# A change to a kernel

A Trainium2 kernel in raw Bass. Each change is traced through the code before it is run; then its result is given, and at the end why.

## The inputs

From the reference program:

~~~python
kernel_name = 'mk_xattn_seq_d2_seqx_r8_a01c1d'
~~~

The reference program's inputs, by name, type and shape:

~~~text
x: float32 [2, 512, 128]
ctx_768: float32 [2, 154, 96]
L0_xattn_Wq: float32 [128, 128]
L0_xattn_bq: float32 [128]
L0_xattn_Wk: float32 [96, 128]
L0_xattn_bk: float32 [128]
L0_xattn_Wv: float32 [96, 128]
L0_xattn_bv: float32 [128]
L0_xattn_Wo: float32 [128, 128]
L0_xattn_bo: float32 [128]
L0_xattn_ln_g: float32 [128]
L0_xattn_ln_b: float32 [128]
L0_xattn_W1: float32 [128, 512]
L0_xattn_b1: float32 [512]
L0_xattn_W2: float32 [512, 128]
L0_xattn_b2: float32 [128]
L1_xattn_Wq1: float32 [128, 1024]
L1_xattn_Wk1: float32 [128, 1024]
L1_xattn_Wv1: float32 [128, 1024]
L1_xattn_Wo1: float32 [1024, 128]
L1_xattn_bo1: float32 [128]
L1_xattn_Wq2: float32 [128, 1024]
L1_xattn_Wk2: float32 [96, 1024]
L1_xattn_Wv2: float32 [96, 1024]
L1_xattn_Wo2: float32 [1024, 128]
L1_xattn_bo2: float32 [128]
L1_xattn_Wp: float32 [128, 1024]
L1_xattn_bp: float32 [1024]
L1_xattn_Wf: float32 [512, 128]
L1_xattn_bf: float32 [128]
L1_xattn_g1: float32 [128]
L1_xattn_b1: float32 [128]
L1_xattn_g2: float32 [128]
L1_xattn_b2: float32 [128]
L1_xattn_g3: float32 [128]
L1_xattn_b3: float32 [128]
~~~

## The kernel

This version passes the check below. Parts that the changes do not touch are left out, as marked.

~~~python
from contextlib import ExitStack
import concourse.bass as bass
from concourse import mybir
P = 128
D = 128
B = 2
N = 512
NT = B * N // P
TB = N // P
C = 96
S = 154
SC = S // 2
H = 16
HD0 = D // H
HD = 64
# ... lines 16 to 18 left out
NPAIR = B * H // 2
PAIRS = H // 2
NQUAD = B * 4
# ... lines 22 to 25 left out
AX = mybir.AxisListType.X
COL = dict(bq0=0, bk0=4, nq0=8, nk0=9, ln_g=10, ln_b=11, b1=12, g1=16, c1=17, g2=18, c2=19, g3=20, c3=21, bp=22)
NCOL = 30
ROW = dict(bv0=0, bo0=1, b20=2, bo1=3, bo2=4, bf=5)
def build(nc, a, out):
    ctx = ExitStack()
    with ctx:
        def sb(name, shape, dt=F32):
            return ctx.enter_context(nc.sbuf_tensor(name, shape, dt))
        def sem(name):
            return ctx.enter_context(nc.semaphore(name))
        cols = sb("cols", [P, NCOL])
        rows = sb("rows", [P, len(ROW), D])
        ident = sb("ident", [P, P])
        ones = sb("ones", [P, HD])
        ctxT = sb("ctxT", [C, B * S])
        X = sb("X", [P, NT, D])
        O = sb("O", [P, NT, D])
        XC = sb("XC", [P, NT, D])
        xnT = sb("xnT", [P, B * N])
        Wq = sb("Wq", [D, INNER])
        Wk = sb("Wk", [D, INNER])
        Wv = sb("Wv", [D, INNER])
        Wo = sb("Wo", [P, PAIRS, D])
        w1 = sb("w1", [D, FF])
# ... lines 51 to 63 stand in the diff
        rstd = sb("rstd", [P, TB, 1])
        pvs = sb("pvs", [P, N])
        work = sb("work", [P, 2, N])
        lnv = sb("lnv", [P, TB, 1])
# ... lines 68 to 76 stand in the diff
        wk0 = Vflat[0:C, 2560:3072].rearrange("p (t n) -> p t n", t=4)
# ... lines 78 to 89 stand in the diff
        half_done = sem("half_done")
        split_done = sem("split_done")
        v0_done = sem("v0_done")
# ... lines 93 to 101 stand in the diff
        pv0_done = sem("pv0_done")
        rinv0_done = sem("rinv0_done")
        norm0_done = sem("norm0_done")
        class Phase:
            def __init__(self, name, rows_of_chunk, chunks):
                self.KC, self.NC = rows_of_chunk, chunks
                self.NK = rows_of_chunk * chunks
                self.units = chunks
                self.name = name
# ... lines 111 to 126 stand in the diff
        xc_done = [sem(f"xc_done{i}") for i in range(4)]
        t_done = [sem(f"t_done{i}") for i in range(4)]
        xn_done = [sem(f"xn_done{i}") for i in range(4)]
        o_read = [sem(f"o_read{i}") for i in range(3)]
# ... lines 131 to 148 left out
        units, freed = [], {}
        def unit(key, semaphore, count):
            freed[key] = (semaphore, count)
            units.append(key)
        for n in range(6):
            unit(("q0", n), full_done, n + 1)
        unit(("v0",), v0_ready, 1)
        for i in range(NQUAD):
            for j in range(4):
                unit(("s0", i, j), exp0_done, 4 * i + j + 1)
# ... lines 159 to 170 stand in the diff
        unit(("t", 0), xn_done[0], B)
        for n in range(B * 2):
            unit(("w1", n), gelu_done, 2 * (n + 1))
        unit(("w2",), w2_read, B)
        unit(("t", 1), xn_done[1], B)
        for t in range(NT):
            unit(("v", 0, t), (va_done if t % 2 == 0 else vd_done)[0], t // 2 + 1)
        pair_units(self_att)
        for t in range(4):
            unit(("v", 1, t), (va_done if t % 2 == 0 else vd_done)[1], t // 2 + 1)
        unit(("o", 1), o_read[1], B)
        unit(("t", 2), xn_done[2], B)
        pair_units(cross_att)
        unit(("o", 2), o_read[2], B)
        unit(("t", 3), xn_done[3], B)
        for n in range(B * 4):
            unit(("wp", n), glu_done, n + 1)
# ... lines 188 to 203 stand in the diff
            def load(key, dst, src):
                sp.dma_start(dst, src).then_inc(ld[key], 16)
            load("xT", xnT[:, :], a["xT"])
            load("wq0", wq0, a["wq0"])
            load("cols", cols[:, :], a["cols"])
            load("ctxT", ctxT[:, :], a["ctxT"])
            load("wk0", wk0, a["wk0"])
            load("wv0", wv0, a["wv0"])
# ... lines 212 to 217 stand in the diff
            load("wv1", Wv[:, :], a["wv1"])
            load("wq1", Wq[:, :], a["wq1"])
            load("wk1", Wk[:, :], a["wk1"])
            load("wo1", Wo[:, :, :], a["wo1"].rearrange("(j p) d -> p j d", p=P))
# ... lines 222 to 249 stand in the diff
                sp.dma_start(y[:, b], O[:, TB * b:TB * (b + 1), :]).then_inc(stored, 16)
            sp.wait_ge(stored, 16 * B)
        @block.gpsimd
        def _(pool):
            steps = [0]
            def link(ins):
                steps[0] += 1
                ins.then_inc(pool_step, 1)
# ... lines 258 to 280 stand in the diff
        @block.scalar
        def _(act):
            steps = [0]
            def link(ins):
                steps[0] += 1
                ins.then_inc(act_step, 1)
                act.wait_ge(act_step, steps[0])
            exp_ln = "natural_log_exp_and_others"
            act.preload_act_table_set(exp_ln)
            for n in range(6):
                act.wait_ge(full_done, n + 1)
# ... lines 292 to 298 stand in the diff
                    act.wait_ge(norm, k)
                return act.activation(pvs[:, :], PV[:, :], ACT.Copy, scale=-1.0)
            def invert(done):
                link(act.activation(work[:, 0, :], DEN[:, :], ACT.Ln))
                act.activation(work[:, 1, :], work[:, 0, :], ACT.Exp, scale=-1.0).then_inc(done, 1)
            for i in range(NQUAD + 1):
                for j in range(4 if i < NQUAD else 0):
                    act.wait_ge(st0_done, 4 * i + j + 1)
                    if i >= 2:
                        act.wait_ge(pv0_done, i - 1)
                    act.activation(PT0[0:SC, i % 2, j], bank(("s0", i, j))[0:SC, :, :], ACT.Exp).then_inc(exp0_done, 1)
# ... lines 310 to 312 left out
            def gain_bias(n, g, c):
                for b in range(B):
                    act.wait_ge(var_done[n], b + 1)
                    link(act.activation(lnv[:, :, :], mv[:, :, 1:2], ACT.Ln))
                    act.activation(rstd[:, :, :], lnv[:, :, :], ACT.Exp, scale=-0.5).then_inc(rs_done[n], 1)
                    scale_features(n, g, c, b)
            def scale_features(n, g, c, b):
                act.wait_ge(t_done[n], b + 1)
                act.activation(xnT[:, b * N:(b + 1) * N], bank(("t", n))[:, b, :], ACT.Identity,
                               scale=cols[:, g:g + 1], bias=cols[:, c:c + 1]).then_inc(xn_done[n], 1)
            def values(n, tiles, r):
                for t in range(0, tiles, 2):
# ... lines 325 to 364 stand in the diff
                b = n // 2
                for mm in range(2):
                    m = 2 * (n % 2) + mm
                    act.activation(AT[:, m, b * N:(b + 1) * N], bank(("w1", n))[:, mm, :], ACT.Gelu,
                                   bias=cols[:, COL["b1"] + m:COL["b1"] + m + 1]).then_inc(gelu_done, 1)
# ... lines 370 to 376 stand in the diff
            attention(cross_att)
            gain_bias(3, COL["g3"], COL["c3"])
            for n in range(B * 4):
                act.wait_ge(wp_done, n + 1)
# ... lines 381 to 383 left out
                act.activation(work[:, n % 2, :], bank(("wp", n))[:, 0, :], ACT.Gelu,
                               bias=cols[:, COL["bp"] + 4 + m:COL["bp"] + 5 + m]).then_inc(gate_done, 1)
        @block.vector
        def _(dve):
            steps, ring = [0], [0]
            def link(ins):
                steps[0] += 1
                ins.then_inc(dve_step, 1)
                dve.wait_ge(dve_step, steps[0])
            def row(name):
                return rows[:, ROW[name], :]
            dve.wait_ge(ld["cols"], 16)
            def full(n):
                dve.wait_ge(q0_done, n + 1)
                if n >= 2:
                    dve.wait_ge(half_done, n - 1)
                    dve.wait_ge(split_done, n - 1)
                if n < 4:
                    dve.tensor_scalar(full0[:, n % 2, :], bank(("q0", n))[:, :, :].rearrange("p b n -> p (b n)"),
                                      cols[:, COL["bq0"] + n:COL["bq0"] + n + 1], HD0 ** -0.5,
                                      ALU.add, ALU.mult).then_inc(full_done, 1)
                else:
                    for u in range(2):
                        t = 2 * (n - 4) + u
                        ins = dve.tensor_scalar(full0[:, n % 2, u * B * S:(u + 1) * B * S], bank(("q0", n))[:, u, 0:B * S],
                                                cols[:, COL["bk0"] + t:COL["bk0"] + t + 1], None, ALU.add)
                    ins.then_inc(full_done, 1)
            def split(n):
                dve.wait_ge(half_done, n + 1)
                if n < 4:
# ... lines 414 to 420 stand in the diff
                if n + 1 < 6:
                    full(n + 1)
                split(n)
            dve.wait_ge(v0_done, 1)
            dve.wait_ge(v0_zero, 1)
            dve.wait_ge(ld["rows"], 16)
            for c in range(4):
                ins = dve.tensor_tensor(V0[:, c, :, 0:HD0],
                                        bank(("v0",))[0:SC, 0, c * D:(c + 1) * D].rearrange("p (h e) -> p h e", h=H),
                                        row("bv0")[0:SC].rearrange("p (h e) -> p h e", h=H), ALU.add)
            ins.then_inc(v0_ready, 1)
            dve.wait_ge(ld["x"], 16)
            for t in range(NT):
                ins = dve.tensor_tensor(X[:, t, :], X[:, t, :], row("b20"), ALU.add)
            link(ins)
            def take():
# ... lines 437 to 443 stand in the diff
                                      take()[:, 0:2 * S].rearrange("p (h k) -> p h k", h=2), AX,
                                      ALU.max).then_inc(m_free, 1)
            for qt in range(TB):
                maxima0(0, qt)
            def negated(n):
                m = take()
                link(dve.tensor_scalar(mneg[0:n, 0, :], m[0:n, :], -1.0, None, ALU.mult))
                dve.scalar_tensor_tensor(mneg[0:n, 1, :], m[0:n, :], -1.0, mneg[0:n, 0, :].bitcast(F32),
                                         ALU.mult, ALU.subtract).then_inc(m_free, 1)
            def divide(dst, done):
                dve.tensor_tensor(pvs[:, :], pvs[:, :], work[:, 1, :], ALU.mult)
                link(dve.tensor_tensor(work[:, 0, :], DEN[:, :], work[:, 1, :], ALU.mult))
                dve.scalar_tensor_tensor(dst, work[:, 0, :], -2.0, pvs[:, :], ALU.add, ALU.mult).then_inc(done, 1)
# ... lines 457 to 467 left out
            def layernorm(n, src, b):
# ... lines 469 to 475 left out
                dve.tensor_scalar(v, v, EPS, None, ALU.add).then_inc(var_done[n], 1)
# ... lines 477 to 493 left out
            for b in range(B):
                dve.wait_ge(o_done[0], b + 1)
# ... lines 496 to 499 left out
            for b in range(B):
                dve.wait_ge(w2_done, b + 1)
                ins = dve.tensor_tensor(O[:, half(b), :], tiles(("w2",), b), O[:, half(b), :], ALU.add)
                ins.then_inc(w2_read, 1)
                dve.wait_ge(w2_read, b + 1)
                link(dve.tensor_tensor(X[:, half(b), :], O[:, half(b), :], X[:, half(b), :], ALU.add))
                layernorm(1, X, b)
            def values(n, tiles_, r):
                for t in range(1, tiles_, 2):
                    dve.wait_ge(v_done[n], t + 1)
                    dve.tensor_copy(V[0:r, t, :].rearrange("p (u n) -> p u n", u=2),
                                    bank(("v", n, t))[0:r]).then_inc(vd_done[n], 1)
# ... lines 512 to 550 stand in the diff
                ins.then_inc(o_read[n], 1)
                dve.wait_ge(o_read[n], b + 1)
                link(dve.tensor_tensor(X[:, half(b), :], O[:, half(b), :], X[:, half(b), :], ALU.add))
# ... lines 554 to 559 left out
            attention(cross_att)
            for b in range(B):
                residual(2, "bo2", b)
            for n in range(B * 4):
                b, m = n // 4, n % 4
                dve.wait_ge(gate_done, n + 1)
                dve.scalar_tensor_tensor(AT[:, m, b * N:(b + 1) * N], bank(("wp", n))[:, 1, :],
                                         cols[:, COL["bp"] + m:COL["bp"] + m + 1], work[:, n % 2, :],
                                         ALU.add, ALU.mult).then_inc(glu_done, 1)
            for b in range(B):
                dve.wait_ge(wf_done, b + 1)
                link(add_row(O, tiles(("wf",), b), "bf", b))
# ... lines 572 to 589 stand in the diff
                    if key not in seen:
                        seen.add(key)
                        pe.wait_ge(ld[key], 16)
            loaded("xT", "wq0")
            for n in range(4):
                u = claim(("q0", n))
                for b in range(B):
                    ins = pe.matmul(u[:, b, :], wq0[:, n, :], xnT[:, b * N:(b + 1) * N], start=True, stop=True)
                ins.then_inc(q0_done, 1)
            loaded("ctxT", "wk0", "wv0")
# ... lines 600 to 608 left out
            def scores_max0(b, qt):
                for hp in range(H // 2):
                    m = claim_m()
                    for v in range(2):
                        h = 2 * hp + v
                        g, t = h // 4, h % 4
                        q = slice(b * N + qt * P, b * N + (qt + 1) * P)
                        ins = pe.matmul(m[:, v * S:(v + 1) * S], Q0[32 * g:32 * g + 24, t, q],
                                        K0[32 * g:32 * g + 24, t, b * S:(b + 1) * S], start=True, stop=True)
# ... lines 618 to 626 stand in the diff
            pe.wait_ge(split_done, 6)
            for qt in range(TB):
                scores_max0(0, qt)
            turn_maxima(lambda qt: mx0[:, 0, qt, :], H)
            for i in range(NQUAD + 1):
                if i < NQUAD:
                    b, g = i // 4, i % 4
                    pe.wait_ge(mrow0, 16 * 8 * (b + 1))
                    for j in range(4):
                        u = claim(("s0", i, j))
# ... lines 637 to 644 left out
                if i >= 1:
# ... lines 646 to 658 left out
                    ins.then_inc(pv0_done, 1)
            def project_out(key, done, act_tiles, w, n, ready):
                u = claim(key)
                for b in range(B):
                    pe.wait_ge(*ready(b))
                    for t in range(TB):
                        for m in range(n):
                            ins = pe.matmul(u[:, b, t * P:(t + 1) * P], act_tiles[:, m, (TB * b + t) * P:(TB * b + t + 1) * P],
                                            w[:, m, :], start=(m == 0), stop=(m == n - 1))
                    ins.then_inc(done, 1)
            def turn(n):
# ... lines 670 to 689 left out
            def values(n, tiles, r, src, w, ready):
                for t in range(tiles):
                    ready(t)
                    u = claim(("v", n, t))
                    for v in range(2):
                        ins = pe.matmul(u[0:r, v, :], src[:, t * r:(t + 1) * r], w[:, v * N:(v + 1) * N], start=True, stop=True)
                    ins.then_inc(v_done[n], 1)
            def project(ph, i, wk, src):
                u = claim((ph.name, "proj", i))
                b, j = i // PAIRS, i % PAIRS
# ... lines 700 to 774 stand in the diff
            pe.wait_ge(va_done[1], 2)
# ... lines 776 to 782 stand in the diff
                pe.wait_ge(xn_done[3], b + 1)
                u = claim(("wp", n))
                pe.matmul(u[:, 0, :], wp[:, FF + m * P:FF + (m + 1) * P], xnT[:, b * N:(b + 1) * N], start=True, stop=True)
                pe.matmul(u[:, 1, :], wp[:, m * P:(m + 1) * P], xnT[:, b * N:(b + 1) * N],
                          start=True, stop=True).then_inc(wp_done, 1)
            project_out(("wf",), wf_done, AT, wf, 4, lambda b: (glu_done, 4 * (b + 1)))
def kernel(**inputs):
    import numpy as np
# ... lines 791 to 794 left out
    def bands(w):
        k = w.shape[0]
        heads = w.reshape(k, 4, 4, HD0)
# ... lines 798 to 802 left out
    cols = np.zeros((P, NCOL), x.dtype)
# ... lines 804 to 809 left out
    for key, name in (("ln_g", "L0_xattn_ln_g"), ("ln_b", "L0_xattn_ln_b"), ("g1", "L1_xattn_g1"), ("c1", "L1_xattn_b1"),
                      ("g2", "L1_xattn_g2"), ("c2", "L1_xattn_b2"), ("g3", "L1_xattn_g3"), ("c3", "L1_xattn_b3")):
# ... lines 812 to 814 left out
    rows = np.stack([get(n) for n in ("L0_xattn_bv", "L0_xattn_bo", "L0_xattn_b2", "L1_xattn_bo1", "L1_xattn_bo2", "L1_xattn_bf")])
    wo0 = np.zeros((4, 32, 4, D), x.dtype)
    wo0[:, 0:HD0] = get("L0_xattn_Wo").reshape(4, 4, HD0, D).transpose(1, 2, 0, 3)
    arrays = {
        "x": x, "xT": x.reshape(B * N, D).T, "ctxT": ctx.reshape(B * S, C).T,
        "wq0": bands(get("L0_xattn_Wq")), "wk0": bands(get("L0_xattn_Wk")), "wv0": get("L0_xattn_Wv"),
        "wo0": wo0.reshape(P, 4, D), "w1": get("L0_xattn_W1"), "w2": get("L0_xattn_W2"),
        "wq1": get("L1_xattn_Wq1"), "wk1": get("L1_xattn_Wk1"), "wv1": get("L1_xattn_Wv1"), "wo1": get("L1_xattn_Wo1"),
        "wq2": get("L1_xattn_Wq2"), "wk2": get("L1_xattn_Wk2"), "wv2": get("L1_xattn_Wv2"), "wo2": get("L1_xattn_Wo2"),
# ... lines 824 to 829 stand in the diff
        array = np.ascontiguousarray(array)
        feed[f"in_{name}"] = array
        args[name] = nc.dram_tensor(f"in_{name}", array.shape, mybir.dt.from_np(array.dtype), kind="ExternalInput").ap()
    out = nc.dram_tensor("out_y", (B, N, D), F32, kind="ExternalOutput").ap()
# ... lines 834 to 836 left out
~~~

## The check

Each version is built for the chip and then run in the instruction-level simulator with its race detector on. The run must end, and the outputs must be finite and agree with the reference within bounds. A version can fail by a data race, a semaphore race, a deadlock, NaN or inf, wrong values, a read of memory that it has not written, or a refusal by the build. The simulator fills memory that was never written with NaN and refuses most reads of bytes that still belong to an earlier tile.

## Change 1, to the kernel above

~~~diff
--- before.py
+++ after.py
@@ -51,13 +51,19 @@
         w2 = sb("w2", [P, 4, D])
         wp = sb("wp", [D, 2 * FF])
         wf = sb("wf", [P, 4, D])
-        R = sb("R", [P, 3, 4, 2, N], F32R)
+        R = sb("R", [P, 3, 2, 2, N], F32R)
         PT = sb("PT", [P, 2, 8, N])
         V = sb("V", [P, NT, INNER])
         AT = sb("AT", [P, 8, B * N])
-        psums = sb("psums", [P, 2, N])
+        psums = sb("psums", [P, 2, 2, N])
+        maxw = sb("maxw", [P, 2, TB, P])
+        mrows = sb("mrows", [P, 2, N], F32R)
+        onesr = sb("onesr", [P, P], F32R)
+        denw = sb("denw", [P, PAIRS, 32])
+        sel = sb("sel", [P, PAIRS, P], F32R)
+        recs = sb("recs", [HD, N])
+        recw = sb("recw", [P, N], F32R)
         mx0 = sb("mx0", [P, B, TB, H])
-        mx = sb("mx", [P, 2, TB, 2])
         mneg = sb("mneg", [H, 2, N], F32R)
         st6 = sb("st6", [P, TB, 6])
         mv = sb("mv", [P, TB, 2])
@@ -68,9 +74,10 @@
         Rflat = R[:, :, :, :, :].rearrange("p a b c n -> p (a b c n)")
         Q0 = Rflat[:, 0:4 * B * N].rearrange("p (t n) -> p t n", t=4)
         K0 = Rflat[:, 4096:4096 + 4 * B * S].rearrange("p (t n) -> p t n", t=4)
-        half0 = Rflat[:, 6144:8192].rearrange("p (u n) -> p u n", u=2)
         PTflat = PT[:, :, :, :].rearrange("p a b n -> p (a b n)")
         full0 = PTflat[:, 0:2048].rearrange("p (u n) -> p u n", u=2)
+        half0 = PTflat[:, 2048:4096].rearrange("p (u n) -> p u n", u=2)
+        selflat = psums[:, 0, :, :].rearrange("p h n -> p (h n)")
         Vflat = V[:, :, :].rearrange("p t n -> p (t n)")
         V0 = Vflat[0:SC, 0:2048].rearrange("p (c h e) -> p c h e", c=4, h=H)
         wq0 = Vflat[:, 2048:2560].rearrange("p (t n) -> p t n", t=4)
@@ -78,12 +85,12 @@
         wo0 = Vflat[:, 3072:3584].rearrange("p (t n) -> p t n", t=4)
         wv0 = Vflat[0:C, 3584:3712]
         PT0 = PT[:, :, :, :].rearrange("p a (j c) n -> p a j c n", c=2)
-        PT1 = PT[:, :, :, :].rearrange("p a (h c) n -> p a h c n", c=4)
+        PT1 = PT[:, :, :, :].rearrange("p a (c h) n -> p a c h n", h=2)
         ST = [ctx.enter_context(nc.psum_tensor(f"ST{i}", [P, 2, N], F32)) for i in range(2)]
         PV = ctx.enter_context(nc.psum_tensor("PV", [P, N], F32))
         DEN = ctx.enter_context(nc.psum_tensor("DEN", [P, N], F32))
         M = [ctx.enter_context(nc.psum_tensor(f"M{i}", [P, N], F32)) for i in range(2)]
-        ld = {k: sem(f"ld_{k}") for k in ("xT", "wq0", "wk0", "ctxT", "wv0", "cols", "rows", "x", "ident", "wo0",
+        ld = {k: sem(f"ld_{k}") for k in ("xT", "wq0", "wk0", "ctxT", "wv0", "cols", "rows", "x", "ident", "wo0", "sel",
                                           "w1", "w2", "wq1", "wk1", "wv1", "wo1", "wq2", "wk2", "wv2", "wo2", "wp", "wf")}
         q0_done = sem("q0_done")
         full_done = sem("full_done")
@@ -93,9 +100,11 @@
         v0_ready = sem("v0_ready")
         v0_zero = sem("v0_zero")
         ones_set = sem("ones_set")
-        kones_set = sem("kones_set")
+        consts_set = sem("consts_set")
         m_full = sem("m_full")
         m_free = sem("m_free")
+        t_full = sem("t_full")
+        mrow_set = sem("mrow_set")
         mrow0 = sem("mrow0")
         st0_done = sem("st0_done")
         exp0_done = sem("exp0_done")
@@ -111,16 +120,19 @@
                 self.proj = sem(f"{name}_proj")
                 self.hi = sem(f"{name}_hi")
                 self.lo = sem(f"{name}_lo")
-                self.mrow = sem(f"{name}_mrow")
                 self.st = sem(f"{name}_st")
                 self.exp = sem(f"{name}_exp")
                 self.sum = sem(f"{name}_sum")
                 self.pv = sem(f"{name}_pv")
                 self.pvs = sem(f"{name}_pvs")
-                self.rinv = sem(f"{name}_rinv")
                 self.den = sem(f"{name}_den")
+                self.rec = sem(f"{name}_rec")
+                self.rhi = sem(f"{name}_rhi")
+                self.rlo = sem(f"{name}_rlo")
+                self.bc = sem(f"{name}_bc")
                 self.norm = sem(f"{name}_norm")
-                self.smax = 2 * TB if chunks == 4 else TB
+            def spread(self, c):
+                return range(4 * c // self.units, 4 * (c + 1) // self.units)
         self_att = Phase("self", P, 4)
         cross_att = Phase("cross", SC, 2)
         o_done = [sem(f"o_done{i}") for i in range(3)]
@@ -159,12 +171,18 @@
         def pair_units(ph):
             order = [("proj", 0), ("proj", 1)]
             for i in range(NPAIR):
-                if i + 2 < NPAIR:
-                    order.append(("proj", i + 2))
-                order += [("st", i, n) for n in range(ph.units)]
+                for c in range(ph.units):
+                    order.append(("st", i, c))
+                    if i == 11:
+                        order += [("bc", 0, m) for m in ph.spread(c)]
+                    if c == 1 and i + 2 < NPAIR:
+                        order.append(("proj", i + 2))
+            order += [("bc", 1, m) for m in range(4)]
             for key in order:
                 if key[0] == "proj":
                     unit((ph.name,) + key, ph.lo, key[1] + 1)
+                elif key[0] == "bc":
+                    unit((ph.name,) + key, ph.norm, 4 * key[1] + key[2] + 1)
                 else:
                     unit((ph.name,) + key, ph.exp, key[1] * ph.units + key[2] + 1)
         unit(("o", 0), o_read[0], B)
@@ -188,16 +206,20 @@
         unit(("wf",), y_done, B)
         place = {key: n for n, key in enumerate(units)}
         per_b = TB * H // 2
-        turned = {("layer0", 0): per_b + 1, ("layer0", 1): 2 * per_b + 2}
+        turned0 = (per_b + 1, 2 * per_b + 2)
         uses = 2 * per_b + 2
+        max_bank, turn_bank = [n % 2 for n in range(uses)], []
         for ph in (self_att, cross_att):
+            ph.first_turn = len(turn_bank)
             for i in range(NPAIR):
-                uses += ph.smax + 1
-                turned[ph.name, i] = uses
+                max_bank += [(uses + n) % 2 for n in range(2 * ph.units)]
+                uses += 2 * ph.units
+                turn_bank.append(uses % 2)
+                uses += 1
         def bank(key):
             return ST[place[key] % 2]
-        def reg(i, kind):
-            return R[:, i % 3, ("AQ", "BQ", "AK", "BK").index(kind)]
+        def head(h):
+            return slice(HD * h, HD * (h + 1))
         block = ctx.enter_context(nc.Block())
         @block.sync
         def _(sp):
@@ -212,6 +234,7 @@
             load("rows", rows[:, :, :], a["rows"])
             load("ident", ident[:, :], a["ident"])
             load("wo0", wo0, a["wo0"])
+            load("sel", selflat, a["sel"])
             load("x", X[:, :, :], a["x"].rearrange("b (t p) d -> p (b t) d", p=P))
             load("w1", w1[:, :], a["w1"])
             load("w2", w2[:, :, :], a["w2"].rearrange("(m p) d -> p m d", p=P))
@@ -222,28 +245,17 @@
             load("wp", wp[:, :], a["wp"])
             load("wf", wf[:, :, :], a["wf"].rearrange("(m p) d -> p m d", p=P))
             for b in range(B):
-                sp.wait_ge(m_free, turned["layer0", b])
+                sp.wait_ge(m_free, turned0[b])
                 for part in range(2):
                     for g in range(4):
                         sp.dma_start(Q0[32 * g + 24 + part:32 * g + 25 + part, :, b * N:(b + 1) * N].bitcast(F32),
                                      mneg[4 * g:4 * g + 4, part, :].bitcast(F32)).then_inc(mrow0, 16)
-            def maxima_rows(ph):
-                for i in range(NPAIR):
-                    sp.wait_ge(m_free, turned[ph.name, i])
-                    if i >= 3:
-                        sp.wait_ge(ph.st, ph.units * (i - 2))
-                    for part in range(2):
-                        sp.dma_start(reg(i, "BQ")[HD + part:HD + part + 1, :, :].bitcast(F32),
-                                     mneg[0:2, part, :].bitcast(F32)).then_inc(ph.mrow, 16)
-            sp.wait_ge(kones_set, 1)
-            maxima_rows(self_att)
             sp.wait_ge(self_att.proj, NPAIR)
             load("wv2", Wv[0:C, :], a["wv2"])
             load("wq2", Wq[:, :], a["wq2"])
             load("wk2", Wk[0:C, :], a["wk2"])
             sp.wait_ge(o_done[1], B)
             load("wo2", Wo[:, :, :], a["wo2"].rearrange("(j p) d -> p j d", p=P))
-            maxima_rows(cross_att)
             y = out.rearrange("b (t p) d -> p b t d", p=P)
             for b in range(B):
                 sp.wait_ge(y_done, b + 1)
@@ -258,23 +270,27 @@
                 pool.wait_ge(pool_step, steps[0])
             pool.memset(ones[:, :], 1.0).then_inc(ones_set, 1)
             pool.memset(V0, 0.0).then_inc(v0_zero, 1)
-            pool.wait_ge(pv0_done, NQUAD)
-            for i in range(3):
-                pool.memset(reg(i, "BQ")[HD:P, :, :].bitcast(F32), 0.0)
-                link(pool.memset(reg(i, "BK")[HD:P, :, :].bitcast(F32), 0.0))
-                ins = pool.memset(reg(i, "BK")[HD:HD + 2, :, :].bitcast(F32), 1.0)
-            ins.then_inc(kones_set, 1)
+            pool.memset(onesr[:, :].bitcast(F32), 1.0)
+            pool.memset(maxw[:, :, :, :], 0.0)
+            link(pool.memset(denw[:, :, :], 0.0))
+            pool.memset(denw[:, 0, PAIRS:32], 1.0)
+            for j in range(PAIRS):
+                pool.memset(denw[:, j, j:j + 1], 1.0)
+            pool.wait_ge(ld["sel"], 16)
+            pool.tensor_copy(sel[:, :, :].rearrange("p j m -> p (j m)"), selflat).then_inc(consts_set, 1)
+            pool.wait_ge(consts_set, 1)
             def sums(ph):
                 for i in range(NPAIR):
-                    pool.wait_ge(ph.exp, ph.units * (i + 1))
-                    if i >= 1:
-                        pool.wait_ge(ph.den, i)
                     p = PT1[0:ph.KC, i % 2]
-                    s = psums[0:ph.KC, :, :]
-                    ins = pool.tensor_tensor(s, p[:, :, 0, :], p[:, :, 1, :], ALU.add)
+                    s = psums[0:ph.KC, i % 2]
+                    pool.wait_ge(ph.exp, ph.units * i + 2)
+                    if i >= 2:
+                        pool.wait_ge(ph.den, i - 1)
+                    ins = pool.tensor_tensor(s, p[:, 0], p[:, 1], ALU.add)
                     for c in range(2, ph.NC):
                         link(ins)
-                        ins = pool.tensor_tensor(s, s, p[:, :, c, :], ALU.add)
+                        pool.wait_ge(ph.exp, ph.units * i + c + 1)
+                        ins = pool.tensor_tensor(s, s, p[:, c], ALU.add)
                     ins.then_inc(ph.sum, 1)
             sums(self_att)
             sums(cross_att)
@@ -292,7 +308,7 @@
                 if n >= 2:
                     act.wait_ge(split_done, n - 1)
                 w = B * N if n < 4 else 2 * B * S
-                act.activation(half0[:, n % 2, 0:w], full0[:, n % 2, 0:w], ACT.Copy).then_inc(half_done, 1)
+                act.activation(half0[:, n % 2, 0:w].bitcast(F32R), full0[:, n % 2, 0:w], ACT.Copy).then_inc(half_done, 1)
             def copy_pv(pv, norm, k):
                 act.wait_ge(pv, k + 1)
                 if k >= 1:
@@ -325,40 +341,53 @@
                     act.wait_ge(v_done[n], t + 1)
                     act.activation(V[0:r, t, :].rearrange("p (u n) -> p u n", u=2), bank(("v", n, t))[0:r],
                                    ACT.Copy).then_inc(va_done[n], 1)
-            def halves(ph, i):
+            def leading(ph, i):
                 act.wait_ge(ph.proj, i + 1)
-                if i >= 3:
-                    act.wait_ge(ph.st, ph.units * (i - 2))
                 u = bank((ph.name, "proj", i))
-                for kind, r0, src, w, scale in (("AQ", 0, 0, N, HD ** -0.5), ("AK", 0, 1, ph.NK, 1.0),
-                                                ("BQ", 0, 0, N, HD ** -0.5), ("AK", HD, 1, ph.NK, 1.0)):
-                    for h in range(2):
-                        ins = act.activation(reg(i, kind)[r0:r0 + HD, h, 0:w], u[HD * h:HD * h + HD, src, 0:w],
-                                             ACT.Copy, scale=scale)
+                if ph.NK == N:
+                    ins = act.activation(R[:, i % 3, 0], u[:, :, :], ACT.Copy)
+                else:
+                    act.activation(R[:, i % 3, 0, 0], u[:, 0, :], ACT.Copy)
+                    ins = act.activation(R[:, i % 3, 0, 1, 0:ph.NK], u[:, 1, 0:ph.NK], ACT.Copy)
                 ins.then_inc(ph.hi, 1)
-            def exponentials(ph, i):
-                per = ph.units // 2
-                for n in range(ph.units):
-                    act.wait_ge(ph.st, ph.units * i + n + 1)
-                    if i >= 2:
-                        act.wait_ge(ph.pv, i - 1)
-                        act.wait_ge(ph.sum, i - 1)
-                    h, c = n // per, 2 * (n % per)
-                    act.activation(PT1[0:ph.KC, i % 2, h, c:c + 2, :], bank((ph.name, "st", i, n))[0:ph.KC, :, :],
-                                   ACT.Exp).then_inc(ph.exp, 1)
+            turns = [0]
+            def maxima_rows(i):
+                k = turns[0]
+                turns[0] += 1
+                act.wait_ge(t_full, k + 1)
+                act.activation(mrows[:, i % 2, :], M[turn_bank[k]][:, :], ACT.Copy).then_inc(mrow_set, 1)
+            def exponentials(ph, i, c):
+                act.wait_ge(ph.st, ph.units * i + c + 1)
+                if i >= 2 and c == 0:
+                    act.wait_ge(ph.pv, i - 1)
+                    act.wait_ge(ph.sum, i - 1)
+                act.activation(PT1[0:ph.KC, i % 2, c], bank((ph.name, "st", i, c))[0:ph.KC, :, :],
+                               ACT.Exp, scale=HD ** -0.5).then_inc(ph.exp, 1)
+            def weighted(ph, i):
+                act.wait_ge(ph.pv, i + 1)
+                b, j = i // PAIRS, i % PAIRS
+                act.activation(AT[:, j, b * N:(b + 1) * N], PV[:, :], ACT.Copy).then_inc(ph.pvs, 1)
+            def inverse_leading(ph, b):
+                act.wait_ge(ph.rec, ph.units * (b + 1))
+                act.activation(recw[0:HD, :], recs[:, :], ACT.Copy).then_inc(ph.rhi, 1)
             def attention(ph):
-                halves(ph, 0)
-                halves(ph, 1)
+                leading(ph, 0)
+                leading(ph, 1)
+                maxima_rows(0)
                 for i in range(NPAIR + 1):
-                    if i + 2 < NPAIR:
-                        halves(ph, i + 2)
-                    if i >= 1:
-                        copy_pv(ph.pv, ph.norm, i - 1).then_inc(ph.pvs, 1)
-                    if i >= 1:
-                        act.wait_ge(ph.den, i)
-                        invert(ph.rinv)
-                    if i < NPAIR:
-                        exponentials(ph, i)
+                    for c in range(ph.units):
+                        if i < NPAIR:
+                            exponentials(ph, i, c)
+                        if i == 10 and c == 0:
+                            inverse_leading(ph, 0)
+                        if c == 1:
+                            if i >= 1:
+                                weighted(ph, i - 1)
+                            if i + 2 < NPAIR:
+                                leading(ph, i + 2)
+                    if i + 1 < NPAIR:
+                        maxima_rows(i + 1)
+                inverse_leading(ph, 1)
             gain_bias(0, COL["ln_g"], COL["ln_b"])
             for n in range(B * 2):
                 act.wait_ge(w1_done, n + 1)
@@ -370,7 +399,6 @@
             act.preload_act_table_set(exp_ln)
             gain_bias(1, COL["g1"], COL["c1"])
             values(0, NT, P)
-            act.wait_ge(kones_set, 1)
             attention(self_att)
             values(1, 4, SC)
             gain_bias(2, COL["g2"], COL["c2"])
@@ -414,7 +442,7 @@
                     w, dst, mask = B * N, Q0[:, n, :], COL["nq0"]
                 else:
                     w, dst, mask = 2 * B * S, K0[:, 2 * (n - 4):2 * (n - 4) + 2, :].rearrange("p t n -> p (t n)"), COL["nk0"]
-                dve.scalar_tensor_tensor(dst, half0[:, n % 2, 0:w].bitcast(F32), cols[:, mask:mask + 1],
+                dve.scalar_tensor_tensor(dst, half0[:, n % 2, 0:w], cols[:, mask:mask + 1],
                                          full0[:, n % 2, 0:w], ALU.mult, ALU.add).then_inc(split_done, 1)
             full(0)
             for n in range(6):
@@ -437,7 +465,7 @@
                 k = ring[0]
                 ring[0] += 1
                 dve.wait_ge(m_full, k + 1)
-                return M[k % 2]
+                return M[max_bank[k]]
             def maxima0(b, qt):
                 for hp in range(H // 2):
                     dve.tensor_reduce(mx0[:, b, qt, 2 * hp:2 * hp + 2],
@@ -512,39 +540,58 @@
             def trailing(ph, i):
                 dve.wait_ge(ph.hi, i + 1)
                 u = bank((ph.name, "proj", i))
+                r = R[:, i % 3]
+                if ph.NK == N:
+                    ins = dve.tensor_tensor(r[:, 1], u[:, :, :], r[:, 0].bitcast(F32), ALU.subtract)
+                else:
+                    dve.tensor_tensor(r[:, 1, 0], u[:, 0, :], r[:, 0, 0].bitcast(F32), ALU.subtract)
+                    ins = dve.tensor_tensor(r[:, 1, 1, 0:ph.NK], u[:, 1, 0:ph.NK], r[:, 0, 1, 0:ph.NK].bitcast(F32),
+                                            ALU.subtract)
+                ins.then_inc(ph.lo, 1)
+            def maxima(ph, i, c):
                 for h in range(2):
-                    dve.scalar_tensor_tensor(reg(i, "AQ")[HD:2 * HD, h, :], u[HD * h:HD * h + HD, 0, :], HD ** -0.5,
-                                             reg(i, "AQ")[0:HD, h, :].bitcast(F32), ALU.mult, ALU.subtract)
-                    ins = dve.tensor_tensor(reg(i, "BK")[0:HD, h, 0:ph.NK], u[HD * h:HD * h + HD, 1, 0:ph.NK],
-                                            reg(i, "AK")[0:HD, h, 0:ph.NK].bitcast(F32), ALU.subtract)
-                ins.then_inc(ph.lo, 1)
-            def maxima(ph, i):
-                for n in range(ph.smax):
                     m = take()
                     if ph.NC == 4:
-                        h, qt = n // TB, n % TB
-                        ins = dve.tensor_reduce(mx[:, i % 2, qt, h:h + 1], m[:, :], AX, ALU.max)
+                        ins = dve.tensor_reduce(maxw[:, i % 2, c, HD * h:HD * h + 1], m[:, :], AX, ALU.max, negate=True)
                     else:
-                        ins = dve.tensor_reduce(mx[:, i % 2, n, :], m[:, 0:2 * S].rearrange("p (h k) -> p h k", h=2),
-                                                AX, ALU.max)
+                        ins = dve.tensor_reduce(maxw[:, i % 2, 2 * c:2 * c + 2, HD * h],
+                                                m[:, 0:2 * S].rearrange("p (t k) -> p t k", t=2), AX, ALU.max, negate=True)
                     ins.then_inc(m_free, 1)
+            def inverse(ph, b, c):
+                w = N // ph.units
+                dve.wait_ge(ph.den, PAIRS * (b + 1))
+                dve.reciprocal(recs[:, c * w:(c + 1) * w], DEN[0:HD, c * w:(c + 1) * w]).then_inc(ph.rec, 1)
+            def inverse_trailing(ph, b):
+                dve.wait_ge(ph.rhi, b + 1)
+                dve.tensor_tensor(recw[HD:P, :], recs[:, :], recw[0:HD, :].bitcast(F32), ALU.subtract).then_inc(ph.rlo, 1)
+            def normalise(ph, b, m):
+                dve.wait_ge(ph.bc, 4 * b + m + 1)
+                dve.wait_ge(ph.pvs, PAIRS * b + 2 * m + 2)
+                t = AT[:, 2 * m:2 * m + 2, b * N:(b + 1) * N]
+                dve.tensor_tensor(t, bank((ph.name, "bc", b, m))[:, :, :], t, ALU.mult).then_inc(ph.norm, 1)
             def attention(ph):
                 trailing(ph, 0)
                 trailing(ph, 1)
-                maxima(ph, 0)
-                negated(2)
-                for i in range(NPAIR + 1):
-                    if i + 1 < NPAIR:
-                        maxima(ph, i + 1)
-                    if i + 2 < NPAIR:
-                        trailing(ph, i + 2)
-                    if i + 1 < NPAIR:
-                        dve.wait_ge(ph.mrow, 32 * (i + 1))
-                        negated(2)
-                    if i >= 1:
-                        dve.wait_ge(ph.rinv, i)
-                        b, j = (i - 1) // PAIRS, (i - 1) % PAIRS
-                        divide(AT[:, j, b * N:(b + 1) * N], ph.norm)
+                for c in range(ph.units):
+                    maxima(ph, 0, c)
+                for i in range(NPAIR):
+                    for c in range(ph.units):
+                        if i + 1 < NPAIR:
+                            maxima(ph, i + 1, c)
+                        if c == 1 and i + 2 < NPAIR:
+                            trailing(ph, i + 2)
+                        if i == 9:
+                            inverse(ph, 0, c)
+                        if i == 10 and c == 0:
+                            inverse_trailing(ph, 0)
+                        if i == 11:
+                            for m in ph.spread(c):
+                                normalise(ph, 0, m)
+                for c in range(ph.units):
+                    inverse(ph, 1, c)
+                inverse_trailing(ph, 1)
+                for m in range(4):
+                    normalise(ph, 1, m)
             def residual(n, name, b):
                 dve.wait_ge(o_done[n], b + 1)
                 ins = add_row(O, tiles(("o", n), b), name, b)
@@ -572,18 +619,19 @@
                 dve.tensor_tensor(O[:, half(b), :], O[:, half(b), :], X[:, half(b), :], ALU.add).then_inc(y_done, 1)
         @block.tensor
         def _(pe):
-            ring = [0]
+            m_uses, m_count = [], [0, 0]
             seen = set()
             def claim(key):
                 k = place[key]
                 if k >= 2:
                     pe.wait_ge(*freed[units[k - 2]])
                 return ST[k % 2]
-            def claim_m():
-                k = ring[0]
-                ring[0] += 1
+            def claim_m(turn=False):
+                k = len(m_uses)
                 if k >= 2:
-                    pe.wait_ge(m_free, k - 1)
+                    pe.wait_ge(*m_uses[k - 2])
+                m_count[turn] += 1
+                m_uses.append((mrow_set if turn else m_free, m_count[turn]))
                 return M[k % 2]
             def loaded(*keys):
                 for key in keys:
@@ -618,9 +666,8 @@
                     ins.then_inc(m_full, 1)
             def turn_maxima(get, n):
                 loaded("ident")
-                waited = ring[0]
+                pe.wait_ge(m_free, m_count[0])
                 m = claim_m()
-                pe.wait_ge(m_free, waited)
                 for qt in range(TB):
                     ins = pe.transpose(m[0:n, qt * P:(qt + 1) * P], get(qt), ident[:, :])
                 ins.then_inc(m_full, 1)
@@ -700,75 +747,103 @@
                 pe.matmul(u[:, 0, :], Wq[:, j * P:(j + 1) * P], xnT[:, b * N:(b + 1) * N], start=True, stop=True)
                 pe.matmul(u[:, 1, 0:ph.NK], wk[:, j * P:(j + 1) * P], src[:, b * ph.NK:(b + 1) * ph.NK],
                           start=True, stop=True).then_inc(ph.proj, 1)
-            def scores_max(ph, i, n):
-                m = claim_m()
-                if n == 0:
+            def scores_max(ph, i, c):
+                if c == 0:
+                    pe.wait_ge(ph.hi, i + 1)
+                r = R[:, i % 3, 0]
+                for h in range(2):
+                    m = claim_m()
+                    for qt, at in ((c, 0),) if ph.NC == 4 else ((2 * c, 0), (2 * c + 1, S)):
+                        ins = pe.matmul(m[:, at:at + ph.NK], r[head(h), 0, qt * P:(qt + 1) * P], r[head(h), 1, 0:ph.NK],
+                                        start=True, stop=True)
+                    ins.then_inc(m_full, 1)
+            def turn_pair(i):
+                pe.wait_ge(m_free, m_count[0])
+                m = claim_m(turn=True)
+                for qt in range(TB):
+                    ins = pe.transpose(m[:, qt * P:(qt + 1) * P], maxw[:, i % 2, qt, :], ident[:, :])
+                ins.then_inc(t_full, 1)
+            def scores(ph, i, c):
+                if c == 0:
                     pe.wait_ge(ph.lo, i + 1)
-                heads = [(n // TB, 0)] if ph.NC == 4 else [(0, 0), (1, S)]
-                for h, at in heads:
-                    ins = pe.matmul(m[:, at:at + ph.NK], reg(i, "AQ")[:, h, (n % TB) * P:(n % TB + 1) * P],
-                                    reg(i, "AK")[:, h, 0:ph.NK], start=True, stop=True)
-                ins.then_inc(m_full, 1)
-            def scores(ph, i):
-                pe.wait_ge(ph.mrow, 32 * (i + 1))
-                per = ph.units // 2
-                for n in range(ph.units):
-                    u = claim((ph.name, "st", i, n))
-                    h = n // per
-                    for v in range(2):
-                        c = 2 * (n % per) + v
-                        k = slice(c * ph.KC, (c + 1) * ph.KC)
-                        pe.matmul(u[0:ph.KC, v, :], reg(i, "AK")[:, h, k], reg(i, "AQ")[:, h, :], start=True, stop=False)
-                        ins = pe.matmul(u[0:ph.KC, v, :], reg(i, "BK")[:, h, k], reg(i, "BQ")[:, h, :],
-                                        start=False, stop=True)
-                    ins.then_inc(ph.st, 1)
+                u = claim((ph.name, "st", i, c))
+                k = slice(c * ph.KC, (c + 1) * ph.KC)
+                for part_k, part_q in ((0, 0), (0, 1), (1, 0)):
+                    for h in range(2):
+                        pe.matmul(u[0:ph.KC, h, :], R[head(h), i % 3, part_k, 1, k], R[head(h), i % 3, part_q, 0, :],
+                                  start=(part_k + part_q == 0), stop=False)
+                return u
+            def less_maxima(ph, i, c, u):
+                if c == 0:
+                    pe.wait_ge(mrow_set, ph.first_turn + i + 1)
+                for h in range(2):
+                    ins = pe.matmul(u[0:ph.KC, h, :], onesr[head(h), 0:ph.KC], mrows[head(h), i % 2, :], start=False, stop=True)
+                ins.then_inc(ph.st, 1)
+            def weigh(ph, n):
+                i, c = n // ph.units, n % ph.units
+                b, j = i // PAIRS, i % PAIRS
+                pe.wait_ge(ph.exp, n + 1)
+                if c == 0 and i >= 1:
+                    pe.wait_ge(ph.pvs, i)
+                for h in range(2):
+                    ins = pe.matmul(PV[head(h), :], V[0:ph.KC, b * ph.NC + c, (2 * j + h) * HD:(2 * j + h + 1) * HD],
+                                    PT1[0:ph.KC, i % 2, c, h, :], start=(c == 0), stop=(c == ph.NC - 1))
+                if c == ph.NC - 1:
+                    ins.then_inc(ph.pv, 1)
+            def denominators(ph, i):
+                b, j = i // PAIRS, i % PAIRS
+                pe.wait_ge(ph.sum, i + 1)
+                if j == 0 and b >= 1:
+                    pe.wait_ge(ph.rec, ph.units * b)
+                for h in range(2):
+                    ins = pe.matmul(DEN[32 * h:32 * h + 32, :], denw[0:ph.KC, j, :], psums[0:ph.KC, i % 2, h, :],
+                                    start=(j == 0), stop=(j == PAIRS - 1))
+                ins.then_inc(ph.den, 1)
+            def spread_inverse(ph, b, m):
+                pe.wait_ge(ph.rlo, b + 1)
+                u = claim((ph.name, "bc", b, m))
+                for v in range(2):
+                    ins = pe.matmul(u[:, v, :], sel[:, 2 * m + v, :], recw[:, :], start=True, stop=True)
+                ins.then_inc(ph.bc, 1)
             def attention(ph, wk, src):
                 project(ph, 0, wk, src)
                 project(ph, 1, wk, src)
-                for n in range(ph.smax):
-                    scores_max(ph, 0, n)
-                turn_maxima(lambda qt: mx[:, 0, qt, :], 2)
+                for c in range(ph.units):
+                    scores_max(ph, 0, c)
+                turn_pair(0)
                 for i in range(NPAIR + 1):
-                    if i + 2 < NPAIR:
-                        project(ph, i + 2, wk, src)
+                    for c in range(ph.units):
+                        n = i * ph.units + c
+                        if i < NPAIR:
+                            u = scores(ph, i, c)
+                            if c > 0:
+                                less_maxima(ph, i, c, u)
+                        if i + 1 < NPAIR:
+                            scores_max(ph, i + 1, c)
+                        if 0 <= n - 2 < NPAIR * ph.units:
+                            weigh(ph, n - 2)
+                        if i < NPAIR and c == 0:
+                            less_maxima(ph, i, c, u)
+                        if i == 11:
+                            for m in ph.spread(c):
+                                spread_inverse(ph, 0, m)
+                        if c == 1 and i + 2 < NPAIR:
+                            project(ph, i + 2, wk, src)
                     if i >= 1:
-                        k = i - 1
-                        pe.wait_ge(ph.exp, ph.units * i)
-                        if k >= 1:
-                            pe.wait_ge(ph.pvs, k)
-                    for c in range(ph.NC):
-                        if i >= 1:
-                            b, j = k // PAIRS, k % PAIRS
-                            for h in range(2):
-                                ins = pe.matmul(PV[HD * h:HD * (h + 1), :],
-                                                V[0:ph.KC, b * ph.NC + c, (2 * j + h) * HD:(2 * j + h + 1) * HD],
-                                                PT1[0:ph.KC, k % 2, h, c, :], start=(c == 0), stop=(c == ph.NC - 1))
-                            if c == ph.NC - 1:
-                                ins.then_inc(ph.pv, 1)
-                        if i + 1 < NPAIR:
-                            for n in range(2):
-                                scores_max(ph, i + 1, 2 * c + n)
-                    if i >= 1:
-                        pe.wait_ge(ph.sum, i)
-                        if i >= 2:
-                            pe.wait_ge(ph.norm, i - 1)
-                        for h in range(2):
-                            ins = pe.matmul(DEN[HD * h:HD * (h + 1), :], ones[0:ph.KC, :], psums[0:ph.KC, h, :],
-                                            start=True, stop=True)
-                        ins.then_inc(ph.den, 1)
-                    if i < NPAIR:
-                        scores(ph, i)
+                        denominators(ph, i - 1)
                     if i + 1 < NPAIR:
-                        turn_maxima(lambda qt: mx[:, (i + 1) % 2, qt, :], 2)
+                        turn_pair(i + 1)
+                for m in range(4):
+                    spread_inverse(ph, 1, m)
             loaded("wv1", "wq1", "wk1", "wo1")
             values(0, NT, P, xnT, Wv, lambda t: pe.wait_ge(xn_done[1], t // TB + 1))
-            pe.wait_ge(kones_set, 1)
+            pe.wait_ge(consts_set, 1)
             pe.wait_ge(va_done[0], NT // 2)
             pe.wait_ge(vd_done[0], NT // 2)
             attention(self_att, Wk, xnT)
             loaded("wv2")
             values(1, 4, SC, ctxT, Wv[0:C, :], lambda t: None)
-            project_out(("o", 1), o_done[1], AT, Wo, PAIRS, lambda b: (self_att.norm, PAIRS * (b + 1)))
+            project_out(("o", 1), o_done[1], AT, Wo, PAIRS, lambda b: (self_att.norm, 4 * (b + 1)))
             loaded("wq2", "wk2")
             turn(2)
             pe.wait_ge(xn_done[2], B)
@@ -776,7 +851,7 @@
             pe.wait_ge(vd_done[1], 2)
             attention(cross_att, Wk[0:C, :], ctxT)
             loaded("wo2", "wp", "wf")
-            project_out(("o", 2), o_done[2], AT, Wo, PAIRS, lambda b: (cross_att.norm, PAIRS * (b + 1)))
+            project_out(("o", 2), o_done[2], AT, Wo, PAIRS, lambda b: (cross_att.norm, 4 * (b + 1)))
             turn(3)
             for n in range(B * 4):
                 b, m = n // 4, n % 4
@@ -824,6 +899,12 @@
         "wp": get("L1_xattn_Wp"), "wf": get("L1_xattn_Wf"), "cols": cols,
         "rows": np.broadcast_to(rows, (P,) + rows.shape), "ident": np.eye(P, dtype=x.dtype),
     }
+    sel = np.zeros((P, PAIRS, P), x.dtype)
+    for j in range(PAIRS):
+        for h in range(2):
+            sel[32 * h + j, j, HD * h:HD * (h + 1)] = 1
+            sel[HD + 32 * h + j, j, HD * h:HD * (h + 1)] = 1
+    arrays["sel"] = sel.reshape(P, PAIRS * P)
     nc = bacc.Bacc("TRN2", target_bir_lowering=False, num_devices=1)
     feed, args = {}, {}
     for name, array in arrays.items():
~~~

### Trace

1. Hunks in order.
- Allocations: R drops to [P,3,2,2,N]; psums is doubled; maxw, mrows, onesr, denw, sel, recs and recw are new; mx is gone.
- Views: half0 moves into PTflat, selflat lies over psums slot 0, PT1 becomes (c h).
- Semaphores: consts_set, t_full, mrow_set, rec, rhi, rlo and bc are added; kones_set, ph.mrow and rinv go; `spread` is added.
- pair_units: proj is placed after chunk 1, "bc" units are added at pair 11 and at the end. max_bank and turn_bank replace turned.
- sync: loads sel and no longer moves maxima rows for the self and cross phases.
- Pool: sets constants and double-buffers psums.
- ACT: leading, maxima_rows, weighted, inverse_leading.
- DVE: trailing, maxima, inverse, inverse_trailing, normalise.
- PE: claim_m, row-tiled scores, less_maxima, weigh, denominators, spread_inverse. project_out waits norm at 4*(b+1).
- Host: builds sel.

2. Space, with FF=512 and INNER=1024 inferred from the views. cols through ctxT take 5192 B. X, O, XC, xnT, Wq, Wk, Wv and Wo take 32768 (37960). w1, w2, wp and wf add 10240 (48200). R 24576, PT, V and AT 32768 each (171080). psums 8192, maxw 4096, mrows 4096, onesr 512, denw 1024, sel 4096, recs and recw 4096 (197192). mx0 512, mneg 4096, the small ones 160, pvs 2048, work 4096: 208104 B. The usable size is about 212992 B, and the old total was 210728 B, so it fits.

3. Views. Rflat has 6144 elements and K0 ends at 4096+1232=5328. half0 sits in PTflat 2048:4096, which PT0's slot 0 overlays. Can an Exp overwrite it early? PE has `pe.wait_ge(split_done, 6)` before any maxima, and every st0 follows, so the last read of half0 is over. selflat has 1024 elements and sel is 8*128. Pool waits `ld["sel"]`, copies, and waits consts_set before its first sum.

4. Constants. denw is zeroed and linked before its ones are written. Columns 8..31 of j=0 are 1, so DEN rows 32h+8.. hold pair 0's sum and the reciprocal stays finite. maxw is zeroed by Pool; DVE has no wait on consts_set, but its `take()` waits m_full, which PE raises after `pe.wait_ge(consts_set, 1)`.

5. R slots. `leading` dropped its wait on ph.st. For i=3, project(3) is issued in PE iteration 1, after scores(0). Matmuls complete in program order per the Trainium skill's TensorE page, so proj reaching 4 covers the reads of slot 0. DVE's read of r[:,0] for pair 0 is covered by lo, which PE awaited in scores(0).

6. M ring. Self: 8 maxima then 1 turn per pair; cross: 4 then 1. PE claims 2 per chunk times units, then a turn, and max_bank/turn_bank append in that order. mrows[i%2] is rewritten after t_full of turn i, which PE issues after less_maxima(i-2). Row 64h of the turned maxw is the negated maximum and the other rows are zero, so the ones-matmul adds it once; the scale is applied afterwards in Exp.

7. Row tiles. Heads 0 and 1 use rows 0-63 and 64-127. Do they write one bank together? scores and less_maxima use u[:, h, :], separate banks; scores_max claims a separate M per head. DEN and PV split by output quadrant with the full row span.

8. DEN and recs. denominators(8) waits rec at units; DVE at i=9 supplies it after den 8, raised at the end of PE iteration 8. inverse_trailing(0) waits rhi 1, which ACT gives in iteration 10, chunk 0, after rec. recw for b=1 follows den 16, after the b=0 spreads. Both inputs of the trailing subtract start at partition 0.

9. ST ring, self, pair 11 (units 4). Order: st0, bc0, st1, bc1, proj13, st2, bc2, st3, bc3. proj13 is two after st(11,1), so it waits exp. bc1 waits bc0's norm 1, which DVE gives in chunk 0. st2 waits bc1's norm 2; DVE runs trailing(13) first, which needs proj13, already free to issue. bc2 waits lo 14. No cycle here.

10. ST ring, cross, pair 11. `cross_att = Phase("cross", SC, 2)` gives units=2, and `range(4 * c // self.units, 4 * (c + 1) // self.units)` gives 0,1 for c=0 and 2,3 for c=1. Order: st(11,0), bc0, bc1, st(11,1), bc2, bc3, proj13. Chunk 0: bc0 waits proj12's lo; bc1 waits exp of st(11,0), whose less_maxima is already issued; st(11,1) waits bc0's norm 1. DVE passes maxima(12,0) and normalises 0 and 1, so it moves.
Chunk 1: bc2 waits bc1's norm 2, satisfied. bc3 waits exp of st(11,1), satisfied. What does project(13) wait for? `pe.wait_ge(*freed[units[k - 2]])` names bc2, recorded as `ph.norm, 4 * key[1] + key[2] + 1` = 3.

11. Who brings norm to 3? DVE at i=11, c=1 runs maxima(12,1), then `if c == 1 and i + 2 < NPAIR: trailing(ph, i + 2)`, and only after it `normalise(ph, 0, m)` for m=2,3. trailing(13) opens with `dve.wait_ge(ph.hi, i + 1)`, hi >= 14. That increment comes from ACT leading(13), which opens with `act.wait_ge(ph.proj, i + 1)`, proj >= 14. Only PE's project(13) gives it, and that is held in claim at norm >= 3. At that point norm is 2, from m=0 and m=1.

12. Could another increment open the cycle? cross norm is raised only by normalise, hi only by leading, proj only by project, each on one queue in written order. Phases own separate semaphores, so self counts do not help. NPAIR is 16 (B*H//2), so 13 < 16 and the branch is taken. The cycle PE(norm 3) → DVE(hi 14) → ACT(proj 14) → PE closes on every schedule.

13. Remaining places. PSUM operands of normalise, reciprocal and trailing are at most one per DVE instruction. Pool touches only SBUF. The last bc units follow weigh and denominators on both phases, and project_out's norm counts 4 and 8 match four normalises per b. Whether the builder accepts each F32R operand cannot be read here.

14. Weighing: buffers, banks and the self phase close. The cross phase at pair 11, chunk 1, holds a cycle of three engines that no timing can avoid, and no earlier fault was found. The forecast is a deadlock.

Verdict before the run: it deadlocks (chance of passing: 4 in 100).

### Result

The version deadlocked.

~~~text
DeadlockException: Deadlock detected!
simulate(): machine quiescent with 26 timeline(s) still parked — deadlock:
  Core 0: ACT waits for PE, PE waits for DVE, DVE waits for ACT.
  Core 0: ACT is stuck at I-935 (Activation, kernel.py:350): cross_proj (Sem156) is 13 and must be >= 14. PE I-4768 (Matmult, kernel.py:748) would add 1, but comes 1 instruction after I-4767, where PE is stuck; 2 more instructions would
~~~

## Trying a fix

Steps 10 and 11 found it. ACT at I-935 is `leading(ph, 13)`, with cross_proj at 13, needing 14; PE I-4768 is the second matmul of `project(13)`, and I-4767, its first, carries the claim's wait. DVE must normalise bc2 before `trailing(ph, 13)`.

~~~diff
--- before.py
+++ after.py
@@ -579,6 +579,4 @@
                         if i + 1 < NPAIR:
                             maxima(ph, i + 1, c)
-                        if c == 1 and i + 2 < NPAIR:
-                            trailing(ph, i + 2)
                         if i == 9:
                             inverse(ph, 0, c)
@@ -588,4 +586,6 @@
                             for m in ph.spread(c):
                                 normalise(ph, 0, m)
+                        if c == 1 and i + 2 < NPAIR:
+                            trailing(ph, i + 2)
                 for c in range(ph.units):
                     inverse(ph, 1, c)
~~~

PE issues cross bc2 and bc3 before `project(13)`, so DVE can raise norm to 4 first, and proj, hi and lo 14 follow. In self, bc1 also precedes proj13, and bc2 still gets lo 14. At i == 9, `inverse` needs only den 8, raised in PE iteration 8. Counts and space stay unchanged. The remaining risk is a hidden fault in the cross tail, the final values or left-out lines. Chance of passing: 87 in 100.

The patched version passed the check.

The run confirms that the reordered DVE queue ends the ring and the outputs agree; the patched version was not run on a chip. The patch cures the fault, but also puts `trailing(ph, 11)` behind the second `inverse`, which the cure does not need. "DVE must normalise bc2 before" holds for the claim order as written; placing `proj` ahead of the pair's later bc units, in both `pair_units` and PE's loop, would instead leave it waiting for norm 2.

## Why change 1 failed

The deciding rule comes from the code: each increment stands behind a wait on its own in-order queue, so a slot's release must not stand behind work that needs the slot. Before the change no pair's ST slot was freed by `ph.norm`, only by `ph.lo` or `ph.exp`. A chip would likely hang too (not run), since the Trainium skill's page on debugging hangs names unsatisfiable semaphore waits as a cause.

The trace in hindsight. Steps 10 and 11 decided it, and step 12 closed the ring by showing that nothing else raises norm, hi or proj.

The failing run already settles step 9's claim that the self phase drains, since it reached the cross phase. The failing build and the patched version both show that the F32R operands left open in step 13 are accepted. The patched version's pass also bears out the rest of the cross phase, which the deadlock had hidden. Step 2 inferred FF and INNER from the views, because their definitions are left out.

To carry over. When units of a new kind join a two-slot PSUM ring, list the claim order for each phase shape and check that the engine freeing a slot does not first wait, directly or through another engine, on work whose claim needs that slot. Here four units per pair drained and two did not.
